# A change to a kernel

A Trainium2 kernel in raw Bass. Each change is traced through the code before it is run; then its result is given, and at the end why.

## The inputs

From the reference program:

~~~python
kernel_name = 'mk_adj_resnorm_d4_adj_r2_35c449'
~~~

The reference program's inputs, by name, type and shape:

~~~text
x: float32 [64, 128, 128]
adj: float32 [128, 128]
L0_gnn_W1: float32 [256, 128]
L0_gnn_b1: float32 [256]
L0_gnn_g1: float32 [256]
L0_gnn_be1: float32 [256]
L0_gnn_W2: float32 [128, 256]
L0_gnn_b2: float32 [128]
L0_gnn_g2: float32 [128]
L0_gnn_be2: float32 [128]
L1_gnn_W: float32 [3, 128, 128]
L1_gnn_bias: float32 [128]
L2_gnn_Wg0: float32 [128, 128]
L2_gnn_bg0: float32 [128]
L2_gnn_Wg1: float32 [128, 128]
L2_gnn_bg1: float32 [128]
L2_gnn_Wih: float32 [4, 512, 128]
L2_gnn_Whh: float32 [4, 512, 128]
L2_gnn_bih: float32 [4, 512]
L2_gnn_bhh: float32 [4, 512]
L3_gnn_W_lin: float32 [128, 128]
L3_gnn_W_val: float32 [128, 128]
L3_gnn_a: float32 [4, 32]
L3_gnn_W_out: float32 [128, 128]
L3_gnn_src: int32 [256]
L3_gnn_dst: int32 [256]
~~~

## The kernel

This version passes the check below. Parts that the changes do not touch are left out, as marked.

~~~python
from contextlib import ExitStack
import concourse.bass as bass
from concourse import mybir
ALU = mybir.AluOpType
ACT = mybir.ActivationFunctionType
AX = mybir.AxisListType
F32 = mybir.dt.float32
F32R = mybir.dt.float32r
I32 = mybir.dt.int32
P = 128
NB = 64
TB = 4
TC = TB * P
NT = NB // TB
# ... lines 15 to 30 left out
ds = bass.ds
V_B1, V_G1, V_BE1, V_B2, V_G2, V_BE2, V_BG0, V_BG1, V_A, V_BIH, V_BHH, V_ALL = 0, 2, 4, 6, 7, 8, 9, 10, 11, 12, 28, 44
def pipeline(eng, n, stages, straight=0):
    depth = max(delay for delay, _ in stages)
    peel = -(-max(depth + 1, straight) // STEPS) * STEPS
    def step(t):
        for d, stage in stages:
            if 0 <= t - d < n:
                stage(t - d, (t - d) % 2, (t - d) // 2, ((t - d) // GT, (t - d) % GT))
    for t in range(peel):
        step(t)
    if peel < n:
        with eng.Fori(peel // STEPS, n // STEPS) as turn:
            for u in range(STEPS):
                for d, stage in stages:
                    stage(STEPS * turn + (u - d), (u - d) % 2, STEPS // 2 * turn + (u - d) // 2,
                          (STEPS // GT * turn + (u - d) // GT, (u - d) % GT))
    for t in range(n, n + depth):
        step(t)
def late(t):
    return not isinstance(t, int) or t >= 2
def tile_of(ap, t):
    return ap[:, ds(t * TC, TC)]
def tile_in(H, at):
    group, quarter = at
    return H[:, ds(group, 1), :, quarter * TB:quarter * TB + TB].rearrange("p o t b -> p (o t) b")
class Scope:
# ... lines 58 to 68 left out
    def sem(self, name):
        return self.ctx.enter_context(self.nc.semaphore(name))
class Chain:
    def __init__(self, eng, sem):
        self.eng, self.sem, self.n = eng, sem, 0
    def __call__(self, ins):
        self.n += 1
        ins.then_inc(self.sem, 1)
        self.eng.wait_ge(self.sem, self.n)
class Norm:
    def __init__(self, sc, name, eps):
        self.st = sc.sb(name + "_st", [P, 2, TB, 6])
        self.mv = sc.sb(name + "_mv", [P, 2, TB, 2])
        self.spare = sc.sb(name + "_spare", [P, 1])
        self.sd = sc.sb(name + "_sd", [P, 2, TB])
        self.rs = sc.sb(name + "_rs", [P, 2, TB])
        self.sh = sc.sb(name + "_sh", [P, 2, TB])
        self.eps = eps
        self.stats_done = sc.sem(name + "_stats_done")
        self.var_done = sc.sem(name + "_var_done")
        self.sd_done = sc.sem(name + "_sd_done")
        self.rs_done = sc.sem(name + "_rs_done")
        self.sh_done = sc.sem(name + "_sh_done")
    def stats(self, dve, z, t, s):
        for b in range(TB):
            dve.bn_stats(self.st[:, s, b, :], z[:, b, :]).then_inc(self.stats_done, 1)
        dve.wait_ge(self.stats_done, TB * t + TB)
        dve.memset(self.spare[:, :], 0.0)
        for b in range(TB):
            dve.bn_aggr(self.mv[:, s, b, :], self.st[:, s, b, :]).then_inc(self.var_done, 1)
# ... lines 99 to 104 stand in the diff
        dve.wait_ge(self.rs_done, t + 1)
        dve.scalar_tensor_tensor(out=self.sh[:, s, :], in0=self.mv[:, s, :, 0], scalar=-1.0, in1=self.rs[:, s, :],
                                 op0=ALU.mult, op1=ALU.mult).then_inc(self.sh_done, 1)
    def apply_act(self, act, z, out, t, s, done):
        act.wait_ge(self.sh_done, t + 1)
        for b in range(TB):
            act.activation(out[:, b, :], z[:, b, :], ACT.Identity, scale=self.rs[:, s, b:b + 1],
                           bias=self.sh[:, s, b:b + 1]).then_inc(done, 1)
    def apply(self, dve, z, out, t, s, done):
        dve.wait_ge(self.sd_done, t + 1)
        dve.reciprocal(self.rs[:, s, :], self.sd[:, s, :]).then_inc(self.rs_done, 1)
        dve.wait_ge(self.rs_done, t + 1)
        for b in range(TB):
            ins = dve.tensor_scalar(out[:, b, :], z[:, b, :], self.mv[:, s, b, 0:1], self.rs[:, s, b:b + 1],
                                    ALU.subtract, ALU.mult)
            ins.then_inc(done, 1)
class SoftmaxBuffers:
    def __init__(self, sc):
# ... lines 123 to 128 left out
        self.e_in, self.chain, self.r_ok, self.turned, self.both_ok, self.m_ps, self.d_ok, self.ex_ok, self.den_ps = (
            sc.sem(n) for n in ("e_in", "soft_chain", "r_ok", "turned", "both_ok", "m_ps", "d_ok", "ex_ok", "den_ps"))
def wide(ap):
    return ap.rearrange("p c r -> p (c r)")
class Softmax:
# ... lines 134 to 137 left out
    def load(self, sp):
        half = self.score_rows[self.f * (NT // 2):(self.f + 1) * (NT // 2)]
        sp.dma_start(self.buf.eT[:, :], half.rearrange("t r e -> (t r) e")).then_inc(self.buf.e_in, 16)
    def scan(self, dve):
        eT = self.buf.eT[:, :]
        dve.wait_ge(self.buf.e_in, 16 * self.f + 16)
        dve.tensor_tensor(eT, eT, self.log_adj[:, :], ALU.add).then_inc(self.buf.chain, 1)
        dve.wait_ge(self.buf.chain, 3 * self.f + 1)
        dve.tensor_tensor_scan(self.buf.run[:, :], self.restart[:, :], eT, FAR, ALU.add, ALU.max).then_inc(self.buf.r_ok, 1)
    def turn(self, pe):
        pe.wait_ge(self.buf.r_ok, self.f + 1)
        for i, rows in enumerate((self.buf.eT, self.buf.run)):
            for c in range(EC):
                at = (EC * i + c) * P
                ins = pe.transpose(self.bank[:, at:at + P], rows[:, P * c:P * c + P], self.ident[:, :])
        ins.then_inc(self.buf.turned, 1)
    def copy(self, dve):
        dve.wait_ge(self.buf.turned, self.f + 1)
        dve.tensor_copy(self.buf.both[:, :, :, :].rearrange("p i c r -> p (i c r)"), self.bank[:, :]).then_inc(self.buf.both_ok, 1)
# ... lines 157 to 162 left out
    def maximum(self, pe):
        pe.wait_ge(self.buf.both_ok, self.f + 1)
        self.over_edges(pe, 0, self.last_of, self.buf.both[:, 1, :, :], self.buf.m_ps)
    def subtract(self, dve):
        dve.wait_ge(self.buf.m_ps, self.f + 1)
        dve.tensor_tensor(wide(self.buf.dE[:, :, :]), wide(self.buf.both[:, 0, :, :]), self.bank[:, 0:EC * P], ALU.subtract).then_inc(self.buf.d_ok, 1)
    def exp(self, act):
        act.wait_ge(self.buf.d_ok, self.f + 1)
        act.activation(wide(self.buf.ex[:, :, :]), wide(self.buf.dE[:, :, :]), ACT.Exp).then_inc(self.buf.ex_ok, 1)
    def total(self, pe):
        pe.wait_ge(self.buf.ex_ok, self.f + 1)
        self.over_edges(pe, 1, self.same, self.buf.ex, self.buf.den_ps)
    def divide(self, dve):
        dve.wait_ge(self.buf.den_ps, self.f + 1)
        dve.reciprocal(wide(self.buf.rd[:, :, :]), self.bank[:, EC * P:2 * EC * P]).then_inc(self.buf.chain, 1)
        dve.wait_ge(self.buf.chain, 3 * self.f + 2)
        dve.tensor_tensor(self.att, self.buf.ex[:, :, :], self.buf.rd[:, :, :], ALU.mult).then_inc(self.buf.chain, 1)
        dve.wait_ge(self.buf.chain, 3 * self.f + 3)
def at_tiles(steps):
    def stage(t, s, j, at):
        if isinstance(t, int) and t in steps:
            steps[t]()
    return stage
def adj_resnorm_kernel(nc, x, adj, W1, b1, g1, be1, W2, b2, g2, be2, W3, bias3, Wg0, bg0, Wg1, bg1,
# ... lines 187 to 189 left out
    score_rows = nc.dram_tensor("score_rows", [NT, BH, NE], F32, kind="Internal").ap()
    with Scope(nc) as top:
# ... lines 192 to 217 left out
        XS = sb("XS", [P, NB, P])
# ... lines 219 to 367 left out
        with Scope(nc) as sc:
# ... lines 369 to 389 left out
            with nc.Block() as block:
# ... lines 391 to 439 left out
                def _(pe):
# ... lines 441 to 459 left out
                    def mix(t, s, j, at):
# ... lines 461 to 489 left out
                def _(act):
# ... lines 491 to 500 left out
                    def copy_hidden(t, s, j, at):
                        for k in range(2):
                            act.wait_ge(hid_done, 2 * t + k + 1)
                            act.activation(HP[:, k, ds(t * TC, TC)], pHid[s][k][:, :], ACT.Identity,
                                           bias=vec[:, V_B1 + k:V_B1 + k + 1]).then_inc(hp_done, 1)
# ... lines 506 to 509 left out
                    for k in range(2):
                        act.wait_ge(var_done, k + 1)
                        act.activation(aff1[:, k, 0:1], mv1[:, k, 1:2], ACT.Sqrt, bias=eps[:, 0:1]).then_inc(root_done, 1)
                @block.vector
                def _(dve):
                    def take_weights(t, s, j, at):
# ... lines 516 to 523 left out
                        elif part == 1:
                            dve.tensor_copy(WoT[:, :], bank[:, 0:P])
                            dve.tensor_scalar(B0[:, :], bank[:, P:2 * P], vec[:, V_BG0:V_BG0 + 1], None, ALU.mult)
                            dve.tensor_scalar(B1[:, :], bank[:, P:2 * P], vec[:, V_BG1:V_BG1 + 1], None, ALU.mult).then_inc(part_used, 1)
                        else:
                            dve.wait_ge(lw_hi, part - 1)
                            dve.tensor_tensor(WT_lo[:, part - 2, :], bank[:, :], WT_hi[:, part - 2, :].bitcast(F32),
                                              ALU.subtract).then_inc(part_used, 1)
                    def count_lower():
                        dve.wait_ge(lower_ok, EC)
                        dve.tensor_reduce(rank[:, :], lower[:, :, :], AX.X, ALU.add).then_inc(rank_ok, 1)
# ... lines 535 to 539 left out
                    def low(t, s, j, at):
                        dve.wait_ge(agg_done, t + 1)
                        dve.tensor_tensor(agg_lo[:, s, :], pMix[s][:, :], agg_hi[:, s, :].bitcast(F32), ALU.subtract).then_inc(low_done, 1)
                    def stats(t, s, j, at):
                        for k in range(2):
                            dve.wait_ge(hp_done, 2 * t + k + 1)
                            dve.bn_stats(st1[:, k, ds(t, 1), :].rearrange("p o s -> p (o s)"), HP[:, k, ds(t * TC, TC)]).then_inc(stat_done, 1)
                    pipeline(dve, NT, [(0, low), (0, take_weights), (2, stats), (0, at_tiles({3: vectors, 8: count_lower}))], straight=12)
                    dve.wait_ge(stat_done, 2 * NT)
# ... lines 549 to 553 left out
        with Scope(nc) as sc:
            hr = sc.sb("hr", [P, 2, 2, TC])
            less = sc.sb("less", [P, EC, NE])
            less_ok, ends_ok = sc.sem("less_ok"), sc.sem("ends_ok")
# ... lines 558 to 561 left out
            src_ok, picked_ps, pool_chain = sc.sem("src_ok"), sc.sem("picked_ps"), sc.sem("pool_chain_b")
            relu_done, out_done, op_done, stat_done, var_done, root_done, chain = (
                sc.sem(n) for n in ("relu_done", "out_done_b", "op_done", "stat_done_b", "var_done_b", "root_done_b", "chain_b"))
            with nc.Block() as block:
# ... lines 566 to 570 left out
                def _(act):
                    def relu(t, s, j, at):
                        if late(t):
                            act.wait_ge(out_done, t - 1)
                        for k in range(2):
                            act.activation(hr[:, s, k, :], HP[:, k, ds(t * TC, TC)], ACT.Relu, scale=aff1[:, k, 2:3],
                                           bias=aff1[:, k, 3:4]).then_inc(relu_done, 1)
                    pipeline(act, NT, [(0, relu)])
                    act.wait_ge(picked_ps, 1)
                    act.copy(picked_rows[:, :, :], pPick[:, 0:EC * P].rearrange("p (c n) -> p c n", c=EC))
                    act.wait_ge(var_done, 1)
                    act.activation(aff2[:, 0:1], mv2[:, 1:2], ACT.Sqrt, bias=eps[:, 0:1]).then_inc(root_done, 1)
                @block.tensor
                def _(pe):
                    def second(t, s, j, at):
                        if late(t):
# ... lines 587 to 591 left out
                    pipeline(pe, NT, [(0, second)])
# ... lines 593 to 597 left out
                def _(pool):
# ... lines 599 to 604 left out
                    link(pool.tensor_tensor(srcdstT[:, :], srcT[:, :], dstT[:, :].bitcast(F32), ALU.add))
# ... lines 606 to 610 left out
                    link(pool.tensor_tensor(ends[:, :], ends[:, :], iota_col[:, :], ALU.subtract))
                    link(pool.tensor_scalar(is_last[:, :], ends[:, :], 1.0, None, ALU.is_equal))
                    for c in range(EC):
                        pool.tensor_scalar(last_of[:, c, :], same[:, c, :], is_last[:, c:c + 1], None, ALU.mult)
                    pool.memset(restart[:, 0:1], 0.0)
                    link(pool.tensor_tensor(restart[:, 1:NE], srow[:, 0, 1:NE], srow[:, 0, 0:NE - 1], ALU.subtract))
                    pool.tensor_scalar(restart[:, 1:NE], restart[:, 1:NE], 0.0, FAR, ALU.is_gt, ALU.mult)
                @block.vector
                def _(dve):
                    def copy(t, s, j, at):
                        dve.wait_ge(out_done, t + 1)
                        dve.tensor_scalar(tile_of(OP, t), pOut[s][:, :], vec[:, V_B2:V_B2 + 1], None, ALU.add).then_inc(op_done, 1)
                    def stats(t, s, j, at):
                        dve.wait_ge(op_done, t + 1)
                        dve.bn_stats(st2[:, ds(t, 1), :].rearrange("p o s -> p (o s)"), tile_of(OP, t)).then_inc(stat_done, 1)
                    def count_ends(t, s, j, at):
                        if isinstance(t, int) and t == 6:
                            dve.wait_ge(less_ok, EC)
                            dve.tensor_reduce(ends[:, :], less[:, :, :], AX.X, ALU.add).then_inc(ends_ok, 1)
                    pipeline(dve, NT, [(1, stats), (0, copy), (1, count_ends)], straight=8)
                    dve.wait_ge(stat_done, NT)
# ... lines 632 to 634 left out
        with Scope(nc) as sc:
            xs, x_in = xs_c, x_in_c
            yT = sc.sb("yT_c", [P, 2, TC])
            z0 = sc.sb("z0", [P, 2, TB, P])
            x1 = sc.sb("x1", [P, 2, TB, P])
            x1_hi = sc.sb("x1_hi", [P, 2, TB, P], F32R)
            x1_lo = sc.sb("x1_lo", [P, 2, TB, P], F32R)
            mixed = sc.sb("mixed", [P, 2, 3, TB, P])
# ... lines 643 to 654 stand in the diff
                    def load(t, s, j, at):
                        if late(t):
                            sp.wait_ge(z0_done, t - 1)
                            load_x(sp, xs, x_in, t, s)
# ... lines 659 to 672 stand in the diff
                @block.tensor
                def _(pe):
                    def turn(t, s, j, at):
                        pe.wait_ge(y_done, t + 1)
                        if late(t):
                            pe.wait_ge(z0_done, t - 1)
                        for b in range(TB):
                            ins = pe.transpose(pTr[s][:, P * b:P * b + P], yT[:, s, P * b:P * b + P], ident[:, :])
                        ins.then_inc(tr_done, 1)
                    def mix(t, s, j, at):
                        pe.wait_ge(lo_done, t + 1)
                        for b in range(TB):
                            if late(t):
                                pe.wait_ge(mixed_done, TB * t + b - 3)
                            elif t:
                                pe.wait_ge(mixed_done, b + 1)
                            pe.matmul(pMx[b][:, 0:3 * P], x1_hi[:, s, b, :], splitT_hi[:, :, :], start=True, stop=False)
                            pe.matmul(pMx[b][:, 0:3 * P], x1_hi[:, s, b, :], splitT_lo[:, :, :], start=False, stop=False)
                            pe.matmul(pMx[b][:, 0:3 * P], x1_lo[:, s, b, :], splitT_hi[:, :, :], start=False, stop=True).then_inc(mx_done, 1)
                    def product(t, s, j, at):
                        if late(t):
                            pe.wait_ge(z1_done, t - 1)
                        for b in range(TB):
                            pe.wait_ge(mixed_done, TB * t + b + 1)
# ... lines 697 to 703 stand in the diff
                        if late(t):
                            act.wait_ge(tr_done, t - 1)
                        act.activation(yT[:, s, :], tile_of(OP, t), ACT.Identity, scale=aff2[:, 2:3], bias=aff2[:, 3:4]).then_inc(y_done, 1)
                    def high(t, s, j, at):
                        act.wait_ge(x1_done, TB * t + TB)
                        if late(t):
                            act.wait_ge(mx_done, TB * t - TB)
                        act.copy(x1_hi[:, s, :, :], x1[:, s, :, :]).then_inc(hi_done, 1)
                    def root0(t, s, j, at):
                        n0.root(act, t, s)
                    def copy_mixed(t, s, j, at):
                        for b in range(TB):
                            act.wait_ge(mx_done, TB * t + b + 1)
                            if late(t) and b == 0:
                                act.wait_ge(prod_done, t - 1)
                            act.copy(mixed[:, s, :, b, :], pMx[b][:, 0:3 * P].rearrange("p (k i) -> p k i", k=3)).then_inc(mixed_done, 1)
# ... lines 720 to 751 stand in the diff
            T_lo = l2.sb("T_lo", [P, QS + NB, P], F32R)
            V_hi, V_lo = (T[:, QS:QS + NB, :] for T in (T_hi, T_lo))
            H_hi, H_lo = (V.rearrange("p b d -> p (b d)").rearrange("p (g t b) -> p g t b", g=GROUPS, b=GB) for V in (V_hi, V_lo))
            with Scope(nc) as sc:
                logs = sc.sb("logs", [P, EC])
                log_spread = sc.sb("log_spread", [P, EC, P])
                picked_ok, log_ok, spread_ok, logrow_ps, pool_chain = (sc.sem(n) for n in ("picked_ok", "log_ok", "spread_ok", "logrow_ps", "pool_chain_d"))
# ... lines 759 to 769 left out
                c_done, a_done, ag_done, g0_done, h1p_done, h1_done, g1_done, gs_done, m2_done, h2p_done, hi_done, h2_done, lo_done = (
                    sc.sem(n) for n in ("c_done", "a_done", "ag_done", "g0_done", "h1p_done", "h1_done", "g1_done", "gs_done",
                                        "m2_done", "h2p_done", "hi_done_d", "h2_done", "lo_done_d"))
                with nc.Block() as block:
                    @block.gpsimd
                    def _(pool):
                        def low(t, s, j, at):
                            pool.wait_ge(h2_done, t + 1)
                            pool.wait_ge(hi_done, t + 1)
                            pool.tensor_tensor(tile_in(H_lo, at), h2[:, s, :, :].rearrange("p b t -> p t b"), tile_in(H_hi, at).bitcast(F32), ALU.subtract).then_inc(lo_done, 1)
                        link = Chain(pool, pool_chain)
                        def spread_logs():
                            pool.wait_ge(log_ok, 1)
                            for c in range(EC):
                                link(pool.tensor_scalar(log_spread[:, c, :], ones[:, :], logs[:, c:c + 1], None, ALU.mult))
                            pool.engine_nop().then_inc(spread_ok, 1)
                        pipeline(pool, NT, [(5, low), (0, at_tiles({4: spread_logs}))])
                    @block.tensor
                    def _(pe):
                        def mix1(t, s, j, at):
                            pe.wait_ge(c_done, t + 1)
                            if late(t):
# ... lines 792 to 795 left out
                        def prod1(t, s, j, at):
                            pe.wait_ge(ag_done, t + 1)
                            if late(t):
                                pe.wait_ge(h1p_done, t - 1)
                            pe.matmul(pH1[s][:, :], Wg0s[:, :], ag[:, s, :], start=True, stop=True).then_inc(g0_done, 1)
                        def prod2(t, s, j, at):
                            pe.wait_ge(h1_done, t + 1)
                            if late(t):
# ... lines 804 to 807 left out
                        def mix2(t, s, j, at):
                            pe.wait_ge(gs_done, t + 1)
                            if late(t):
# ... lines 811 to 814 left out
                        pipeline(pe, NT, [(1, mix1), (2, prod1), (3, prod2), (4, mix2)])
                        pe.wait_ge(spread_ok, 1)
                        pe.wait_ge(ag_done, NT)
# ... lines 818 to 821 left out
                    def _(act):
                        def c1(t, s, j, at):
# ... lines 824 to 826 left out
                            act.copy(ag[:, s, :], pAg[s][:, :]).then_inc(ag_done, 1)
# ... lines 828 to 832 left out
                        def c2(t, s, j, at):
# ... lines 834 to 836 left out
                            act.copy(gs[:, s, :, :], pG[s][:, :].rearrange("p (b d) -> p b d", b=TB)).then_inc(gs_done, 1)
                        def r2(t, s, j, at):
                            act.wait_ge(h2p_done, t + 1)
                            if late(t):
                                act.wait_ge(lo_done, t - 1)
                            act.activation(h2[:, s, :, :], h2p[:, s, :, :], ACT.Relu).then_inc(h2_done, 1)
                        def log_picked():
                            act.wait_ge(picked_ok, 1)
                            act.activation(logs[:, :], picked[:, :], ACT.Ln, bias=log_eps[:, 0:1]).then_inc(log_ok, 1)
                        pipeline(act, NT, [(1, c1), (2, r1), (3, c2), (4, r2), (0, at_tiles({3: log_picked}))])
                    @block.vector
                    def _(dve):
                        def fetch(t, s, j, at):
                            if late(t):
                                dve.wait_ge(a_done, t - 1)
                            dve.tensor_copy(xc[:, s, :, :], XS[:, ds(t * TB, TB), :]).then_inc(c_done, 1)
                        def a1(t, s, j, at):
# ... lines 854 to 856 left out
                            dve.tensor_tensor(h1p[:, s, :, :], pH1[s][:, :].rearrange("p (b d) -> p b d", b=TB),
                                              B0[:, :].unsqueeze(1).broadcast_to([P, TB, P]), ALU.add).then_inc(h1p_done, 1)
                        def a2(t, s, j, at):
# ... lines 860 to 862 left out
                            dve.tensor_tensor(h2p[:, s, :, :], pH2[s][:, :].rearrange("p (b d) -> p b d", b=TB),
                                              B1[:, :].unsqueeze(1).broadcast_to([P, TB, P]), ALU.add).then_inc(h2p_done, 1)
                            dve.wait_ge(h2p_done, t + 1)
                            dve.tensor_scalar(tile_in(H_hi, at), h2p[:, s, :, :].rearrange("p b t -> p t b"), 0.0, None, ALU.max).then_inc(hi_done, 1)
                        def sum_picked():
                            dve.tensor_reduce(picked[:, :], dst1h[:, :, :], AX.X, ALU.add).then_inc(picked_ok, 1)
# ... lines 869 to 871 left out
            with Scope(nc) as sc:
# ... lines 873 to 878 left out
                gate_ps, gate_sb, cell_done, tanh_done, h_done, hi_done, lo_done, fc_done, ig_done = (
                    sc.sem(n) for n in ("gate_ps", "gate_sb", "cell_done", "tanh_done", "h_done", "hi_done", "lo_done", "fc_done", "ig_done"))
# ... lines 881 to 931 left out
                def over(eng, visit, flush):
                    n = g = l = 0
                    for turns, part in PLAN:
# ... lines 935 to 938 left out
                        def turn(it):
                            dg = dl = 0
                            ts = None
                            for q, (pi, k, step, more) in enumerate(part):
                                prev = ts
                                ts = TileStep(pi, k, more, it, step, size * it + (n + q), per_g * it + (g + dg), per_l * it + (l + dl),
                                              size * it + needs[q] if needs[q] else None)
                                ts.slot = (n + q) % 2
                                ts.place = PLACE[pi, k]
                                visit(ts, prev)
                                dg += len(ts.gates)
                                dl += step > 0
                            flush(ts)
# ... lines 952 to 961 left out
                with nc.Block() as block:
                    @block.tensor
                    def _(pe):
                        def visit(ts, prev):
                            if ts.needs is not None:
                                pe.wait_ge(lo_done, ts.needs)
# ... lines 968 to 981 left out
                    def _(act):
                        def gate(ts, i):
                            g = ts.gates[i]
                            if g == O and not ts.fresh:
                                act.wait_ge(lo_done, ts.n - 1)
                            act.wait_ge(gate_ps, ts.g + i + 1)
                            act.activation(cols(G[:, ts.slot, g, :], ts), cols(pG[ts.slot][g], ts),
                                           ACT.Tanh if g == G_ else ACT.Sigmoid,
                                           bias=lstm_b[:, 4 * ts.pi + g:4 * ts.pi + g + 1]).then_inc(gate_sb, 1)
# ... lines 991 to 1004 left out
                    def _(dve):
                        def finish(ts):
# ... lines 1007 to 1009 left out
                            dve.tensor_tensor(h, cols(G[:, ts.slot, O, :], ts), cols(G[:, ts.slot, G_, :], ts), ALU.mult).then_inc(h_done, 1)
# ... lines 1011 to 1015 left out
                        def visit(ts, prev):
                            i_, f_, g_ = (cols(G[:, ts.slot, g, :], ts) for g in (I, F, G_))
                            cell = cols(S_c[:, ts.place, :], ts)
                            if ts.step:
                                dve.wait_ge(cell_done, ts.n)
                                dve.wait_ge(gate_sb, ts.g + 1)
                                dve.tensor_tensor(f_, f_, cell, ALU.mult).then_inc(fc_done, 1)
# ... lines 1023 to 1025 left out
                                dve.tensor_tensor(i_, i_, g_, ALU.mult).then_inc(ig_done, 1)
                                dve.wait_ge(fc_done, ts.l + 1)
                                dve.wait_ge(ig_done, ts.l + 1)
                                dve.tensor_tensor(cell, f_, i_, ALU.add).then_inc(cell_done, 1)
                            else:
                                dve.wait_ge(gate_sb, ts.g + 2)
                                dve.tensor_tensor(cell, i_, g_, ALU.mult).then_inc(cell_done, 1)
# ... lines 1033 to 1036 left out
                    def _(pool):
                        def visit(ts, prev):
                            pool.wait_ge(hi_done, ts.n + 1)
                            h = cols(G[:, ts.slot, O, :], ts)
                            if ts.ends:
                                pool.tensor_tensor(ts.windows(H_lo), h.rearrange("p (w b) -> p w b", b=GB),
                                                   ts.windows(H_hi).bitcast(F32), ALU.subtract).then_inc(lo_done, 1)
                            else:
                                pool.tensor_tensor(cols(S_lo[:, ts.place, :], ts), h, cols(S_hi[:, ts.place, :], ts).bitcast(F32), ALU.subtract).then_inc(lo_done, 1)
# ... lines 1046 to 1049 left out
            soft_buf = SoftmaxBuffers(l3)
            sT = l3.sb("sT", [P, 2, NE])
            s_out = [l3.sem(f"s_out{i}") for i in range(2)]
            soft_tables = (l3.ps("pSoft"), score_rows, log_adj, restart, last_of, same, ident, att)
            with Scope(nc) as sc:
                hs = sc.sb("hs", [P, 2, TB, P])
                z2 = sc.sb("z2", [P, 2, TB, P])
# ... lines 1057 to 1060 left out
                n2 = Norm(sc, "n2", eps[:, 0:1])
# ... lines 1062 to 1066 left out
                hs_done, tr_done, z_done, x3_done, trx_done, x3T_done, x3l_done, qv_ps, qv_hi, qv_lo, e_ps, lin_done, pos_done, s_ps, s_sb = (
                    sc.sem(n) for n in ("hs_done", "tr_done_f", "z_done_f", "x3_done", "trx_done", "x3T_done", "x3l_done", "qv_ps", "qv_hi", "qv_lo",
                                        "e_ps", "lin_done", "pos_done", "s_ps", "s_sb"))
                soft = Softmax(0, soft_buf, *soft_tables)
# ... lines 1071 to 1074 left out
                    return bank[:, :].rearrange("p (b v d) -> p b v d", b=2, v=2)
                with nc.Block() as block:
                    @block.gpsimd
                    def _(pool):
                        def whole(t, s, j, at):
                            if late(t):
# ... lines 1081 to 1090 stand in the diff
                        def turn(t, s, j, at):
                            pe.wait_ge(hs_done, t + 1)
                            if t:
                                pe.wait_ge(z_done, t)
                            for b in range(TB):
                                ins = pe.transpose(pT[:, P * b:P * b + P], hs[:, s, b, :], ident[:, :])
                            ins.then_inc(tr_done, 1)
                        def turn_x(t, s, j, at):
                            if t:
                                pe.wait_ge(x3l_done, t)
                            for b in range(TB):
                                pe.wait_ge(x3_done, TB * t + b + 1)
                                ins = pe.transpose(pX[:, P * b:P * b + P], XS[:, TB * t + b, :], ident[:, :])
                            ins.then_inc(trx_done, 1)
                        def project(t, s, j, at):
# ... lines 1106 to 1115 left out
                        def gather(t, s, j, at):
# ... lines 1117 to 1125 left out
                        def score(t, s, j, at):
                            if t:
                                pe.wait_ge(s_sb, t)
                            pe.wait_ge(lin_done, t + 1)
                            pe.wait_ge(pos_done, t + 1)
                            for b in range(TB):
                                for i, L in enumerate((L_lin, L_pos)):
# ... lines 1133 to 1140 stand in the diff
                            n2.root(act, t, s)
                        def copy_x(t, s, j, at):
                            act.wait_ge(trx_done, t + 1)
                            if late(t):
                                act.wait_ge(qv_ps, 2 * t - 2)
                            act.copy(x3T_hi[:, s, :, :], pX[:, :].rearrange("p (b d) -> p b d", b=TB)).then_inc(x3T_done, 1)
                        def high(t, s, j, at):
                            if late(t):
                                act.wait_ge(e_ps, t - 1)
                            act.wait_ge(hs_done, GT * at[0] + GT)
                            for q in range(2):
                                act.wait_ge(qv_ps, 2 * t + q + 1)
                                act.copy(two_places(T_hi, t, s, q), by_half(pQV[q])).then_inc(qv_hi, 1)
                        def leaky(t, s, j, at):
                            if late(t):
                                act.wait_ge(s_ps, t - 1)
                            act.wait_ge(e_ps, t + 1)
                            act.mul(L_lin[:, s, :], pE[:, :], SLOPE).then_inc(lin_done, 1)
                            act.activation(L_pos[:, s, :], pE[:, :], ACT.Relu, scale=1.0 - SLOPE).then_inc(pos_done, 1)
                        def copy_s(t, s, j, at):
                            act.wait_ge(s_ps, t + 1)
# ... lines 1162 to 1168 stand in the diff
                            tl = slice(t * TB, t * TB + TB)
                            dve.wait_ge(tr_done, t + 1)
                            if late(t):
                                dve.wait_ge(x3_done, TB * t - TB)
# ... lines 1173 to 1180 stand in the diff
                        def low(t, s, j, at):
# ... lines 1182 to 1189 stand in the diff
                            sp.wait_ge(s_sb, t + 1)
                            for b in range(TB):
                                sp.dma_start(score_rows[ds(t, 1), HEADS * b:HEADS * b + HEADS, :].rearrange("o r e -> (o r) e"),
                                             sT[HR * b:HR * b + HEADS, s, :]).then_inc(s_out[s], 16)
                        def load_half():
# ... lines 1195 to 1201 stand in the diff
                z3 = sc.sb("z3", [P, 2, TB, P])
                os_ = sc.sb("os_", [P, 2, TB, P])
                n3 = Norm(sc, "n3", eps[:, 0:1])
                pVg = [[sc.ps(f"pVg{i}{c}") for c in range(EC)] for i in range(2)]
# ... lines 1206 to 1212 stand in the diff
                with nc.Block() as block:
                    @block.tensor
                    def _(pe):
                        def gather(t, s, j, at):
                            for c in range(EC):
                                if late(t):
                                    pe.wait_ge(pr_done, EC * t + c - 3)
                                for i, part in enumerate((V_hi, V_lo)):
                                    ins = pe.matmul(pVg[s][c][:, :], dstT[:, P * c:P * c + P], part[:, ds(t * TB, TB), :], start=(i == 0), stop=(i == 1))
                                ins.then_inc(vg_ps, 1)
                        def combine(t, s, j, at):
                            pe.wait_ge(pr_done, EC * t + EC)
                            if late(t):
# ... lines 1226 to 1230 left out
                        def output(t, s, j, at):
                            pe.wait_ge(y_sb, t + 1)
                            if late(t):
                                pe.wait_ge(z_done, t)
                            elif t:
                                pe.wait_ge(z_done, 1)
# ... lines 1237 to 1243 stand in the diff
                        def copy_y(t, s, j, at):
                            act.wait_ge(y_ps, t + 1)
                            if late(t):
                                act.wait_ge(o_ps, t - 1)
                            act.copy(yT[:, s, :, :], pY[s][:, :].rearrange("p (b d) -> p b d", b=TB)).then_inc(y_sb, 1)
                        def root(t, s, j, at):
                            n3.root(act, t, s)
                        def apply3(t, s, j, at):
                            if late(t):
                                act.wait_ge(o_out[s], 16 * j)
                            n3.apply_act(act, z3[:, s, :, :], os_[:, s, :, :], t, s, o_done)
                        pipeline(act, NT, [(1, copy_y), (3, apply3), (2, root), (0, at_tiles({4: lambda: soft.exp(act)}))], straight=8)
                    @block.vector
                    def _(dve):
                        def weigh(t, s, j, at):
                            for c in range(EC):
                                dve.wait_ge(vg_ps, EC * t + c + 1)
                                if late(t):
                                    dve.wait_ge(y_ps, t - 1)
                                dve.tensor_tensor(pr[:, s, c, :, :].rearrange("p b (h d) -> p (b h) d", h=HEADS),
                                                  pVg[s][c][:, :].rearrange("p (r d) -> p r d", d=HD),
                                                  att[:, c, ds(t * BH, BH)].unsqueeze(2).broadcast_to([P, BH, HD]), ALU.mult).then_inc(pr_done, 1)
                        def stats3(t, s, j, at):
                            dve.wait_ge(o_ps, t + 1)
                            if late(t):
                                dve.wait_ge(o_done, TB * t - TB)
                            dve.tensor_tensor(z3[:, s, :, :], pZ[:, :].rearrange("p (b d) -> p b d", b=TB), XS[:, ds(t * TB, TB), :], ALU.add).then_inc(z_done, 1)
                            dve.wait_ge(z_done, t + 1)
# ... lines 1272 to 1278 stand in the diff
                    def _(sp):
                        def store(t, s, j, at):
                            sp.wait_ge(o_done, TB * t + TB)
                            sp.dma_start(out_tiles[:, ds(t, 1), :, :].rearrange("n o b d -> n (o b) d"), os_[:, s, :, :]).then_inc(o_out[s], 16)
                        for i in range(2):
                            sp.wait_ge(s_out[i], 16 * TB * (NT // 2))
                        soft.load(sp)
                        pipeline(sp, NT, [(0, store)])
                        for s in range(2):
                            sp.wait_ge(o_out[s], 16 * (NT // 2))
# ... lines 1289 to 1308 left out
~~~

## The check

Each version is built for the chip and then run in the instruction-level simulator with its race detector on. The run must end, and the outputs must be finite and agree with the reference within bounds. A version can fail by a data race, a semaphore race, a deadlock, NaN or inf, wrong values, a read of memory that it has not written, or a refusal by the build. The simulator fills memory that was never written with NaN and refuses most reads of bytes that still belong to an earlier tile.

## Change 1, to the kernel above

~~~diff
--- before.py
+++ after.py
@@ -99,6 +99,9 @@
     def root(self, act, t, s):
         act.wait_ge(self.var_done, TB * t + TB)
         act.activation(self.sd[:, s, :], self.mv[:, s, :, 1], ACT.Sqrt, bias=self.eps).then_inc(self.sd_done, 1)
+    def scale(self, dve, t, s):
+        dve.wait_ge(self.sd_done, t + 1)
+        dve.reciprocal(self.rs[:, s, :], self.sd[:, s, :]).then_inc(self.rs_done, 1)
     def shift(self, dve, t, s):
         dve.wait_ge(self.sd_done, t + 1)
         dve.reciprocal(self.rs[:, s, :], self.sd[:, s, :]).then_inc(self.rs_done, 1)
@@ -643,12 +646,13 @@
             z1 = sc.sb("z1", [P, 2, TB, P])
             pool_chain = sc.sem("pool_chain_c")
             n0, n1 = Norm(sc, "n0", eps[:, 0:1]), Norm(sc, "n1", eps[:, 0:1])
+            BA = 3
             pTr = [sc.ps(f"pTr{i}") for i in range(2)]
             pMx = [sc.ps(f"pMx{i}") for i in range(4)]
             pO = [sc.ps(f"pO_c{i}") for i in range(2)]
             hi_done, lo_done = sc.sem("hi_done_c"), sc.sem("lo_done_c")
-            y_done, tr_done, z0_done, x1_done, xb_done, mx_done, mixed_done, prod_done, z1_done, x2_done = (
-                sc.sem(n) for n in ("y_done", "tr_done", "z0_done", "x1_done", "xb_done", "mx_done", "mixed_done", "prod_done", "z1_done", "x2_done"))
+            y_done, tr_done, z0_done, x1_done, xb_done, mx_done, mixed_done, prod_done, z1_done, x2_done, x2p_done = (
+                sc.sem(n) for n in ("y_done", "tr_done", "z0_done", "x1_done", "xb_done", "mx_done", "mixed_done", "prod_done", "z1_done", "x2_done", "x2p_done"))
             with nc.Block() as block:
                 @block.sync
                 def _(sp):
@@ -659,14 +663,29 @@
                     pipeline(sp, NT, [(0, load)])
                 @block.gpsimd
                 def _(pool):
+                    def apply0(t, s, j, at):
+                        if late(t):
+                            pool.wait_ge(lo_done, t - 1)
+                            pool.wait_ge(xb_done, t - 1)
+                        pool.wait_ge(n0.sh_done, t + 1)
+                        for b in range(TB):
+                            pool.tensor_scalar(x1[:, s, b, :], z0[:, s, b, :], n0.rs[:, s, b:b + 1], n0.sh[:, s, b:b + 1],
+                                               ALU.mult, ALU.add).then_inc(x1_done, 1)
                     def low(t, s, j, at):
                         pool.wait_ge(hi_done, t + 1)
+                        if late(t):
+                            pool.wait_ge(mx_done, TB * t - TB)
                         pool.tensor_tensor(x1_lo[:, s, :, :], x1[:, s, :, :], x1_hi[:, s, :, :].bitcast(F32), ALU.subtract).then_inc(lo_done, 1)
                     def add_bias(t, s, j, at):
                         pool.wait_ge(x1_done, TB * t + TB)
                         pool.tensor_tensor(XS[:, ds(t * TB, TB), :], x1[:, s, :, :],
                                            bias3_all[:, :].unsqueeze(1).broadcast_to([P, TB, P]), ALU.add).then_inc(xb_done, 1)
-                    pipeline(pool, NT, [(2, low), (2, add_bias)])
+                    def apply1(t, s, j, at):
+                        pool.wait_ge(n1.sh_done, t + 1)
+                        for b in range(BA, TB):
+                            pool.tensor_scalar(XS[:, TB * t + b, :], z1[:, s, b, :], n1.rs[:, s, b:b + 1], n1.sh[:, s, b:b + 1],
+                                               ALU.mult, ALU.add).then_inc(x2p_done, 1)
+                    pipeline(pool, NT, [(2, apply0), (2, add_bias), (6, apply1), (2, low)], straight=NT)
                     link = Chain(pool, pool_chain)
                     for c in range(EC):
                         link(pool.tensor_tensor(dst1h[:, c, :], dst1h[:, c, :], picked_rows[:, c, :], ALU.mult))
@@ -697,7 +716,7 @@
                             for k in range(3):
                                 ins = pe.matmul(pO[s][:, P * b:P * b + P], mixed[:, s, k, b, :], W3s[:, k, :], start=(k == 0), stop=(k == 2))
                         ins.then_inc(prod_done, 1)
-                    pipeline(pe, NT, [(1, turn), (3, product), (2, mix)])
+                    pipeline(pe, NT, [(1, turn), (4, product), (3, mix)])
                 @block.scalar
                 def _(act):
                     def norm_y(t, s, j, at):
@@ -720,32 +739,35 @@
                     def root1(t, s, j, at):
                         n1.root(act, t, s)
                     def apply1(t, s, j, at):
-                        n1.apply_act(act, z1[:, s, :, :], XS[:, ds(t * TB, TB), :], t, s, x2_done)
-                    pipeline(act, NT, [(2, high), (0, norm_y), (1, root0), (5, apply1), (2, copy_mixed), (4, root1)])
+                        act.wait_ge(n1.sh_done, t + 1)
+                        for b in range(BA):
+                            act.activation(XS[:, TB * t + b, :], z1[:, s, b, :], ACT.Identity, scale=n1.rs[:, s, b:b + 1],
+                                           bias=n1.sh[:, s, b:b + 1]).then_inc(x2_done, 1)
+                    pipeline(act, NT, [(0, norm_y), (1, root0), (6, apply1), (2, high), (5, root1), (3, copy_mixed)], straight=NT)
                 @block.vector
                 def _(dve):
                     def stats0(t, s, j, at):
                         dve.wait_ge(tr_done, t + 1)
                         dve.wait_ge(x_in[s], 16 * j + 16)
+                        if late(t):
+                            dve.wait_ge(x1_done, TB * t - TB)
                         dve.tensor_tensor(z0[:, s, :, :], pTr[s][:, :].rearrange("p (b d) -> p b d", b=TB), xs[:, s, :, :], ALU.add).then_inc(z0_done, 1)
                         dve.wait_ge(z0_done, t + 1)
                         n0.stats(dve, z0[:, s, :, :], t, s)
-                    def apply0(t, s, j, at):
-                        if late(t):
-                            dve.wait_ge(lo_done, t - 1)
-                            dve.wait_ge(xb_done, t - 1)
-                        n0.apply(dve, z0[:, s, :, :], x1[:, s, :, :], t, s, x1_done)
+                    def shift0(t, s, j, at):
+                        n0.shift(dve, t, s)
                     def stats1(t, s, j, at):
                         dve.wait_ge(prod_done, t + 1)
                         dve.wait_ge(xb_done, t + 1)
                         if late(t):
-                            dve.wait_ge(x2_done, TB * t - TB)
+                            dve.wait_ge(x2_done, BA * (t - 1))
+                            dve.wait_ge(x2p_done, (TB - BA) * (t - 1))
                         dve.tensor_tensor(z1[:, s, :, :], pO[s][:, :].rearrange("p (b d) -> p b d", b=TB), XS[:, ds(t * TB, TB), :], ALU.add).then_inc(z1_done, 1)
                         dve.wait_ge(z1_done, t + 1)
                         n1.stats(dve, z1[:, s, :, :], t, s)
                     def shift1(t, s, j, at):
                         n1.shift(dve, t, s)
-                    pipeline(dve, NT, [(1, stats0), (5, shift1), (1, apply0), (4, stats1)])
+                    pipeline(dve, NT, [(1, stats0), (5, stats1), (1, shift0), (5, shift1)])
         zero_scope.__exit__(None, None, None)
         with Scope(nc) as l2:
             T_hi = l2.sb("T_hi", [P, QS + NB, P], F32R)
@@ -1081,10 +1103,10 @@
                                 pool.wait_ge(tr_done, t - 1)
                             pool.tensor_tensor(hs[:, s, :, :].rearrange("p b t -> p t b"), tile_in(H_hi, at).bitcast(F32), tile_in(H_lo, at).bitcast(F32), ALU.add).then_inc(hs_done, 1)
                         def apply2(t, s, j, at):
-                            pool.wait_ge(n2.sh_done, t + 1)
+                            pool.wait_ge(n2.rs_done, t + 1)
                             for b in range(TB):
-                                pool.tensor_scalar(XS[:, TB * t + b, :], z2[:, s, b, :], n2.rs[:, s, b:b + 1], n2.sh[:, s, b:b + 1],
-                                                   ALU.mult, ALU.add).then_inc(x3_done, 1)
+                                pool.tensor_scalar(XS[:, TB * t + b, :], z2[:, s, b, :], n2.mv[:, s, b, 0:1], n2.rs[:, s, b:b + 1],
+                                                   ALU.subtract, ALU.mult).then_inc(x3_done, 1)
                         pipeline(pool, NT, [(0, whole), (1, apply2)], straight=NT)
                     @block.tensor
                     def _(pe):
@@ -1133,8 +1155,8 @@
                                     ins = pe.matmul(pS[HR * b:HR * b + HR, 0:NE], a_heads[:, :], L[:, s, NE * b:NE * b + NE],
                                                     start=(i == 0), stop=(i == 1), tile_position=(0, HR * b))
                             ins.then_inc(s_ps, 1)
-                        pipeline(pe, NT, [(1, turn), (4, gather), (2, turn_x), (3, project), (5, score),
-                                           (5, at_tiles({13: lambda: soft.turn(pe), 14: lambda: soft.maximum(pe)}))], straight=NT)
+                        pipeline(pe, NT, [(1, turn), (6, score), (3, project), (2, turn_x), (4, gather),
+                                           (5, at_tiles({12: lambda: soft.turn(pe), 13: lambda: soft.maximum(pe), 15: lambda: soft.total(pe)}))], straight=NT)
                     @block.scalar
                     def _(act):
                         def root(t, s, j, at):
@@ -1162,7 +1184,7 @@
                             if late(t):
                                 act.wait_ge(s_out[s], 16 * TB * j)
                             act.copy(sT[:, s, :], pS[:, 0:NE]).then_inc(s_sb, 1)
-                        pipeline(act, NT, [(1, root), (4, leaky), (2, copy_x), (3, high), (5, copy_s), (5, at_tiles({15: lambda: soft.exp(act)}))], straight=NT)
+                        pipeline(act, NT, [(3, high), (1, root), (2, copy_x), (4, leaky), (5, copy_s), (5, at_tiles({14: lambda: soft.exp(act)}))], straight=NT)
                     @block.vector
                     def _(dve):
                         def stats2(t, s, j, at):
@@ -1173,8 +1195,8 @@
                             dve.tensor_tensor(z2[:, s, :, :], pT[:, :].rearrange("p (b d) -> p b d", b=TB), XS[:, tl, :], ALU.add).then_inc(z_done, 1)
                             dve.wait_ge(z_done, t + 1)
                             n2.stats(dve, z2[:, s, :, :], t, s)
-                        def shift2(t, s, j, at):
-                            n2.shift(dve, t, s)
+                        def scale2(t, s, j, at):
+                            n2.scale(dve, t, s)
                         def x_low(t, s, j, at):
                             dve.wait_ge(x3T_done, t + 1)
                             dve.tensor_tensor(x3T_lo[:, s, :, :], pX[:, :].rearrange("p (b d) -> p b d", b=TB), x3T_hi[:, s, :, :].bitcast(F32), ALU.subtract).then_inc(x3l_done, 1)
@@ -1182,8 +1204,8 @@
                             for q in range(2):
                                 dve.wait_ge(qv_hi, 2 * t + q + 1)
                                 dve.tensor_tensor(two_places(T_lo, t, s, q), by_half(pQV[q]), two_places(T_hi, t, s, q).bitcast(F32), ALU.subtract).then_inc(qv_lo, 1)
-                        pipeline(dve, NT, [(1, stats2), (2, x_low), (1, shift2), (3, low),
-                                            (5, at_tiles({12: lambda: soft.scan(dve), 14: lambda: soft.copy(dve), 15: lambda: soft.subtract(dve)}))], straight=NT)
+                        pipeline(dve, NT, [(3, low), (1, scale2), (2, x_low), (0, stats2),
+                                            (5, at_tiles({11: lambda: soft.scan(dve), 12: lambda: soft.copy(dve), 13: lambda: soft.subtract(dve), 15: lambda: soft.divide(dve)}))], straight=NT)
                     @block.sync
                     def _(sp):
                         def store(t, s, j, at):
@@ -1195,7 +1217,7 @@
                             for i in range(2):
                                 sp.wait_ge(s_out[i], 16 * TB * (NT // 4))
                             soft.load(sp)
-                        pipeline(sp, NT, [(5, at_tiles({11: load_half})), (5, store)])
+                        pipeline(sp, NT, [(5, at_tiles({9: load_half})), (5, store)])
             with Scope(nc) as sc:
                 pr = sc.sb("pr", [P, 2, EC, TB, P])
                 yT = sc.sb("yT_h", [P, 2, TB, P])
@@ -1206,7 +1228,6 @@
                 pY = [sc.ps(f"pY{i}") for i in range(2)]
                 pZ = sc.ps("pZ")
                 soft = Softmax(1, soft_buf, *soft_tables)
-                soft_before = Softmax(0, soft_buf, *soft_tables)
                 vg_ps, pr_done, y_ps, y_sb, o_ps, z_done, o_done = (
                     sc.sem(n) for n in ("vg_ps", "pr_done", "y_ps", "y_sb", "o_ps", "z_done_h", "o_done"))
                 o_out = [sc.sem(f"o_out{i}") for i in range(2)]
@@ -1237,7 +1258,7 @@
                             for b in range(TB):
                                 ins = pe.matmul(pZ[:, P * b:P * b + P], yT[:, s, b, :], WoT[:, :], start=True, stop=True)
                             ins.then_inc(o_ps, 1)
-                        pipeline(pe, NT, [(0, at_tiles({0: lambda: soft_before.total(pe)})), (0, gather), (1, combine), (2, output),
+                        pipeline(pe, NT, [(0, gather), (1, combine), (2, output),
                                           (0, at_tiles({1: lambda: soft.turn(pe), 3: lambda: soft.maximum(pe), 5: lambda: soft.total(pe)}))], straight=8)
                     @block.scalar
                     def _(act):
@@ -1272,7 +1293,6 @@
                             n3.stats(dve, z3[:, s, :, :], t, s)
                         def shift3(t, s, j, at):
                             n3.shift(dve, t, s)
-                        soft_before.divide(dve)
                         pipeline(dve, NT, [(0, weigh), (3, shift3), (2, stats3),
                                            (0, at_tiles({0: lambda: soft.scan(dve), 2: lambda: soft.copy(dve), 4: lambda: soft.subtract(dve), 6: lambda: soft.divide(dve)}))], straight=8)
                     @block.sync
~~~

### Trace

1. Hunks in order.
 - `Norm.scale`: new; a reciprocal into `rs` that increments `rs_done`.
 - Block c: `BA = 3` and semaphore `x2p_done`.
 - Pool c: new `apply0` (z0 to x1), an added wait in `low`, new `apply1` for b = 3, and a new pipeline.
 - PE c: product delay 3 to 4, mix 2 to 3.
 - ACT c: `apply1` covers b = 0..2, reordered, straight.
 - DVE c: `stats0` gains an `x1_done` wait, `shift0` replaces `apply0`, `stats1` waits on two counts.
 - Block f: `apply2` uses mv and rs. PE, ACT and DVE are reordered; softmax half 0 moves earlier and gains total and divide; its load moves from tile 11 to 9.
 - Block h: `soft_before` is removed.

2. Block c, z0. The new reader is Pool `apply0`, behind `pool.wait_ge(n0.sh_done, t + 1)`. `shift` waits `sd_done` and `rs_done` before its last instruction, and `stats0` waits `z0_done` before its statistics, so z0, rs and sh are all written. On overwrite, `stats0(t)` waits `x1_done >= 4t-4`. At t = 2 that is 4, all of `apply0(0)`; at t = 15 it is 56, tiles 0..13. The same wait precedes `shift0(t)` on DVE, covering rs and sh.

3. x1 slots. Its readers are `high`, `low` and `add_bias`. `apply0(t)` waits `lo_done >= t-1` and `xb_done >= t-1`, and `low(t-2)` itself waited `hi_done >= t-1`, so `high(t-2)` is finished too. The Trainium skill's GPSIMD reference says consecutive Pool instructions are no barrier between cores; here `add_bias` waits `x1_done` 4t+4 and `low` waits `hi_done`, so the reads do not depend on Pool order. x1_hi and x1_lo both wait `mx_done >= 4t-4`, which is `mix(t-2)`.

4. z1 and XS. ACT adds 3 per tile, Pool 1. `stats1(t)` waits `x2_done >= 3(t-1)` and `x2p_done >= t-1`: at t = 2, 3 and 1; at t = 15, 42 and 14. Those are exactly tiles up to t-2. XS rows 4t..4t+2 go to ACT and 4t+3 to Pool, disjoint. Both wait `n1.sh_done`, which follows `z1_done`, so DVE's read of XS is over; `stats1` waited `xb_done`, so Pool's bias write is ordered as well.

5. Can the new block c order deadlock? At step T, PE runs turn(T-1), product(T-4), mix(T-3). Product needs the ACT copy of T-4 and stats1(T-6), both from the previous step; mix needs low(T-3) and copy_mixed(T-4), also previous.
 - DVE: stats0(T-1) needs turn(T-1) now and apply0(T-3) earlier. stats1(T-5) needs product(T-5), earlier. shift0 needs root0(T-1), which needs only stats0(T-1) and, ahead of it on ACT, norm_y(T) with turn(T-2).
 - ACT `high(T-2)` needs Pool `apply0(T-2)`, which needs shift0(T-2), earlier. Root1(T-5) needs stats1(T-5), ahead of shift1 on DVE. copy_mixed(T-3) needs mix(T-3), present, and product(T-5), past.
 - Pool apply1(T-6) needs shift1(T-6), earlier; low needs high of this step.
 No cycle. The first trips drop waits only where slots are fresh.

6. Addressing. `XS[:, TB * t + b, :]` needs a Python integer. With `straight=NT` the peel is at least 16, so `if peel < n` is false on ACT and Pool. PE and DVE may stay in Fori, using only `ds` and linear counts. Pool touches SBUF only, and its tensor_scalar form is the one `apply2` already had.

7. Block c PSUM: `product` waits `z1_done >= t-1`, releasing pO[s]; `mix` waits for `copy_mixed(t-1)` of bank b; `turn` waits `z0_done >= t-1`. `mixed[s]` is released by `prod_done >= t-1`. All hold for the new delays.

8. Block f, Norm n2. Pool now reads mv after the statistics. Does `rs_done` cover mv? The reciprocal waited `sd_done`, and root waited `var_done` 4t+4, so yes. Is mv overwritten early? `stats2(t)` waits `x3_done >= 4t-4`, which is apply2(t-2). `scale` has no wait after its reciprocal, so could root(t) overwrite sd[s] under reciprocal(t-2)? Root(t) needs var_done of t, after that same x3_done wait, which implies rs_done t-1. Ordered. (z - mean) * rs equals the old z * rs - mean * rs.

9. Block f order. Move the PE label back by one: turn(T), score(T-5), project(T-2), turn_x(T-1), gather(T-3). ACT: high(T-3), root(T-1), copy_x(T-2), leaky(T-4), copy_s(T-5). DVE: low(T-3), scale2(T-1), x_low(T-2), stats2(T). Pool: whole(T), apply2(T-1).
 turn(T) needs whole(T) and stats2(T-1). score(T-5) needs leaky(T-5) and copy_s(T-6), both past. copy_s(T-5), last on ACT, needs score(T-5). high's `hs_done` count for tile 0 is 4 if GT is 4, giving whole(3) at T = 3, which needs only turn(1). GT is not printed, but the wait is unchanged. low needs high, scale2 needs root, apply2 needs scale2, turn_x needs apply2. No cycle on the printed lines.

10. PE now runs project(t+1) ahead of gather(t), and gather(t+1) ahead of score(t). Before, score(t) had waited `lin_done` and `pos_done` ahead of gather(t+1), perhaps releasing pE; gather(t) could likewise have covered pQV for project(t+1). The bodies of `project` and `gather` are left out, so whether they hold their own waits cannot be read. The neighbours `turn`, `turn_x` and `score` each wait explicitly for their bank's reader.

11. Early load at tile 9: it waits 256 on both `s_out`. Stores 0..8 have been issued. Could store(8) fill slot 0's count before tile 6 lands? copy_s(8) waits `s_out[0] >= 16*4*4 = 256`, and store(8) waits `s_sb >= 9`, so 256 was reached by tiles 0, 2, 4, 6 alone. Store(9) comes after the load, so slot 1 is exact. Rows 0..7 are what half 0 reads.

12. Softmax 0 steps: scan 16, PE turn 17, copy 17, maximum 18, subtract 18, exp 19, total 20, divide 20. PE turn follows r_ok, copy follows turned, maximum follows both_ok, exp follows d_ok, total follows ex_ok. All lie within each pipeline's range (depth 5 or 6, so last step 20 or 21). ACT's copy_s(14) before exp needs score(14), PE step 20, ahead of total there. Total writes the bank after subtract finished through d_ok and ex_ok; divide follows den_ps.

13. Removal in h: chain reaches 3 in f and scan(1) waits 4; den_ps is 1 then 2. The att half is written before the block ends. `att` is passed in from outside this scope; its allocation is not printed. `weigh` reads it in the next block, after `divide`'s closing wait.

14. Nothing printed fails. The riskiest new access is Pool reading `n2.mv` while DVE rotates slots, closed by `dve.wait_ge(x3_done, TB * t - TB)`. Residual risk is a hidden order dependence in `project` or `gather`, which would show as a PSUM race. The forecast is a pass.

Verdict before the run: it passes the check (chance of passing: 80 in 100).

### Result

The version deadlocked.

~~~text
DeadlockException: Deadlock detected!
simulate(): machine quiescent with 24 timeline(s) still parked — deadlock:
  core 0 I-7622: parked on SemWait { wait: SyncWait { sync_type: semaphore, id: 208, ant_name: Some("r_ok"), wait_mode: sem_ge_imm, wait_value: Some(1), wait_reg: None }, receive_overhead_ns: 29 }
  core 0 I-7976: parked on SemWait { wait: SyncWait { sync_type: semaphore, id: 235, ant_name: Some("s_ps"), wait_mode: sem_ge_imm, wait_value: Some(13), wait_reg: None }, receive_overhead_ns: 4 }
  core 0 I-8346: parked on SemWait { wait: SyncWait { sync_type: semaphore, id: 206, ant_name: Some("e_in"), wait_mode: sem_ge_imm, wait_value: Some(16), wait_reg: None }, receive_overhead_ns: 7 }
[cut]
~~~

## Trying a fix

The shown part of the cut message has `e_in` at 16 unreached in `scan`, `r_ok` at 1 in PE's `turn` and `s_ps` at 13 in `copy_s(12)`, whose `score(12)` comes at PE step 18, behind `turn` at 17. Only `load` raises `e_in`. SP's pipeline has no `straight`: its peel is `max(6, 0)` rounded up to STEPS (left out, likely giving 8). Key 11 meant step 16, in the tail with an integer t; the change to key 9 means step 14, inside `Fori`, where `at_tiles` rejects the non-integer t. The load is never issued. A repair must make step 14 straight; `straight=NT` does so and keeps the early load, which key 11 would give up. The other printed `at_tiles` pipelines reach all their keys in straight steps.

~~~diff
--- before.py
+++ after.py
@@ -1218,5 +1218,5 @@
                                 sp.wait_ge(s_out[i], 16 * TB * (NT // 4))
                             soft.load(sp)
-                        pipeline(sp, NT, [(5, at_tiles({9: load_half})), (5, store)])
+                        pipeline(sp, NT, [(5, at_tiles({9: load_half})), (5, store)], straight=NT)
             with Scope(nc) as sc:
                 pr = sc.sb("pr", [P, 2, EC, TB, P])
~~~

With 16 straight steps `load_half` runs at SP step 14, after `store(8)` and before `store(9)`. Both its counts of 256 come from tiles 0 to 7, so `e_in` reaches 16, then `r_ok`, and `score(12)` can follow. `store` already runs with integer tiles in the peel and tail. The remaining risk is a fault the deadlock hid: softmax half 0 in its new place, or the left-out waits of `project` and `gather`. A pass is likely. Chance of passing: 86 in 100.

The patched version passed the check.

The pass confirms that the load is now issued and that softmax half 0 runs to its end at its new steps. The patch cures the fault: it emits `load_half`, that is its two waits on `s_out` and the missing DMA, and keeps the early load. The try's "must" is too strict: key 11, step 16, would also emit the load (not run), only later. It gives up the `Fori` of that one SP pipeline. The peel of 8 in the try was a guess, as `STEPS` is left out. The patched version was not run on a chip.

## Why change 1 failed

The rule comes from the code: a stage guarded by `isinstance(t, int)` is emitted only in steps where `t` is a Python integer, and any other step drops it silently. Before the change, 11 + 5 = 16 put the load in the closing `range(n, n + depth)`. A chip would hang too (not run): no emitted instruction raises `e_in` before that wait, and the Trainium skill's page on debugging hangs names unsatisfiable semaphore waits as a cause.

The trace in hindsight. Step 11 went wrong. It took the load as issued and checked only its `s_out` counts and its rows, which are right. It never asked whether step 14 of the SP pipeline is emitted with an integer `t`. Step 6 had read `if peel < n` and applied it to block c only. Step 12 tested whether the softmax steps lie "within each pipeline's range", which is weaker than lying outside the `Fori`, and it did not list the SP load.

The guard in `at_tiles`, the missing `straight` on that one call and 9 + 5 = 14 < 16 showed the risk. `STEPS` is not printed, but the arguments `straight=8`, `straight=12` and `straight=NT` would all give the same peel if it were 16, which pointed to a shorter peel here.

Step 10's doubt about `project` and `gather` did not come true; the patched version keeps that order and passes. Half of its premise is also false: the old list had `(4, gather)` ahead of `(5, score)`, so `gather(t+1)` already ran ahead of `score(t)` before the change. Of the two orders that it names, only that of `project(t+1)` and `gather(t)` is new. Step 14's "Nothing printed fails" is false too, since the printed `pipeline` and `at_tiles` already point to the skipped load.

To carry over. When a one-off stage behind an `isinstance(t, int)` guard moves to another tile, or its delay or the pipeline's depth or `straight` changes, add the delay to the tile and check that the step falls in the peeled head or the tail of that engine's own pipeline. Count the emitted increment as well as the wait.
